# A change to a kernel

A Trainium2 kernel in Tile. Each change is traced through the code before it is run; then its result is given, and at the end why.

## The inputs

From the reference program:

~~~python
kernel_name = 'mk_seq_postln_d1_jaxref_r4_feef26'
_drawn_inputs = setup_inputs
def setup_inputs(seed: int=0):
    np.random.seed(seed)
    _w = jnp.asarray
    def _L0_attn_setup():
        import jax, jax.numpy as jnp
        import numpy as np
        B, N, C = (8, 1024, 256)
        key = jax.random.key(seed)
        k1, k2, k3 = jax.random.split(key, 3)
        x = jax.random.normal(k1, (B, N, C), dtype=jnp.float32)
        w_qkv = jax.random.normal(k2, (3 * C, C), dtype=jnp.float32) * C ** (-0.5)
        w_conv1 = jax.random.normal(k3, (C,), dtype=jnp.float32) * C ** (-0.5)
        return {'x': x, 'w_qkv': w_qkv, 'w_conv1': w_conv1}
    _L0_attn_in = _L0_attn_setup()
    def _L0_ffn_setup():
        import jax, jax.numpy as jnp
        import numpy as np
        D = 256
        H = 192
        E = 8
        K = 2
        NS = 2
        ROUTE_SCALE = 1.0
        def _gated_mlp(x, w1, w2):
            h = x @ w1.T
            y, g = jnp.split(h, 2, axis=-1)
            return y * jax.nn.silu(g) @ w2.T
        key = jax.random.key(seed)
        ks = jax.random.split(key, 6)
        s = 0.02
        return {'x': jax.random.normal(ks[0], (2, 256, D), jnp.float32), 'gate_w': jax.random.normal(ks[1], (E, D), jnp.float32) * s, 'W1': jax.random.normal(ks[2], (E, 2 * H, D), jnp.float32) * s, 'W2': jax.random.normal(ks[3], (E, D, H), jnp.float32) * s, 'Ws1': jax.random.normal(ks[4], (2 * NS * H, D), jnp.float32) * s, 'Ws2': jax.random.normal(ks[5], (D, NS * H), jnp.float32) * s}
    _L0_ffn_in = _L0_ffn_setup()
    _d = {'L0_attn_x': _L0_attn_in['x'], 'L0_attn_w_qkv': _L0_attn_in['w_qkv'], 'L0_attn_w_conv1': _L0_attn_in['w_conv1'], 'L0_ffn_gate_w': _L0_ffn_in['gate_w'], 'L0_ffn_W1': _L0_ffn_in['W1'], 'L0_ffn_W2': _L0_ffn_in['W2'], 'L0_ffn_Ws1': _L0_ffn_in['Ws1'], 'L0_ffn_Ws2': _L0_ffn_in['Ws2']}
    _x0 = _d['L0_attn_x']
    _d['L0_attn_x'] = jax.random.normal(jax.random.fold_in(jax.random.key(seed), 1), (2, 2048, 256), dtype=_x0.dtype)
    del _x0
    return _d
def setup_inputs(seed=0):
    import zlib
    import numpy as np
    out = dict(_drawn_inputs(seed))
    spreads = {}
    factors = {'L0_ffn_gate_w': 8.0,
     'L0_ffn_W1': 8.0,
     'L0_ffn_W2': 8.0,
     'L0_ffn_Ws1': 2.875,
     'L0_ffn_Ws2': 2.794}
    for name, (base, spread) in spreads.items():
        noise = np.random.default_rng([zlib.crc32(name.encode()), seed]).standard_normal(out[name].shape)
        drawn = base * np.exp(spread * noise) if base else spread * noise
        out[name] = jnp.asarray(drawn.astype(out[name].dtype))
    for name, factor in factors.items():
        out[name] = (out[name] * factor).astype(out[name].dtype)
    return out
~~~

## The kernel

This version passes the check below. Lines that stand in the diff are not repeated here, as marked.

~~~python
from contextlib import ExitStack
import concourse.bass as bass
import concourse.tile as tile
from concourse import mybir
from concourse.bass import IndirectOffsetOnAxis, ds
from concourse._compat import with_exitstack
F32 = mybir.dt.float32
F32R = mybir.dt.float32r
F16 = mybir.dt.float16
I32 = mybir.dt.int32
AF = mybir.ActivationFunctionType
ALU = mybir.AluOpType
AX = mybir.AxisListType
PSUM = bass.MemoryType.PSUM
DRAM = bass.MemoryType.DRAM
P = 128
D = 256
E = 8
H = 192
HS = 384
NBATCH = 2
TPB = 16
NT = NBATCH * TPB
T = NT * P
# ... lines 25 to 66 stand in the diff
    G.affine_select(out=ident, in_=onesf, pattern=[[-1, P]], compare_op=ALU.is_equal,
                    fill=0.0, base=0, channel_multiplier=1)
    ones16 = cst.tile([P, P], F16, name="ones16")
    G.memset(ones16, 1.0)
# ... lines 71 to 192 stand in the diff
        V.tensor_scalar(y.bitcast(I32), v.bitcast(I32), 1, None, ALU.logical_shift_right)
        V.tensor_scalar(y.bitcast(I32), y.bitcast(I32), -1, 0x5F3759DF, ALU.mult, ALU.add)
        for _ in range(3):
# ... lines 196 to 399 stand in the diff
    def l1(b):
        if b % 4 == 0:
            _, vs = nc.values_load_multi_w_load_instructions(
                bexp[0:1, b:b + 4], engines=[mybir.EngineType.PE], min_val=0, max_val=E - 1,
                skip_runtime_bounds_check_because="counted on chip over the 8 experts")
            for j in range(4):
# ... lines 406 to 431 stand in the diff
        st["A", b] = (A, Lo, wb)
    def l2(b):
        A, Lo, wb = st.pop(("A", b))
# ... lines 435 to 453 stand in the diff
            ta(b - 1)
        if 0 <= b + 2 < NBLK:
# ... lines 456 to 496 stand in the diff
    from concourse.bass_utils import run_bass_kernel_spmd
    g = {k: np.asarray(v) for k, v in inputs.items()}
    wqkv = g["L0_attn_w_qkv"]
    arrays = {
        "x": g["L0_attn_x"].reshape(T, D),
        "wq": wqkv[0:D],
        "wkT": wqkv[D:2 * D].T,
        "wv": wqkv[2 * D:3 * D],
        "wvT": wqkv[2 * D:3 * D].T,
        "wc": g["L0_attn_w_conv1"],
        "gwT": g["L0_ffn_gate_w"].T,
        "w1T": g["L0_ffn_W1"].transpose(0, 2, 1),
        "w2T": g["L0_ffn_W2"].transpose(0, 2, 1),
        "ws1T": g["L0_ffn_Ws1"].T,
        "ws2T": g["L0_ffn_Ws2"].T,
    }
    arrays = {k: np.ascontiguousarray(v) for k, v in arrays.items()}
    nc = bacc.Bacc("TRN2", target_bir_lowering=False, num_devices=1)
    args = [nc.dram_tensor(k, v.shape, mybir.dt.from_np(v.dtype), kind="ExternalInput").ap()
            for k, v in arrays.items()]
    res = nc.dram_tensor("res", (T, D), F32, kind="ExternalOutput").ap()
    with tile.TileContext(nc) as tc:
        moe_block(tc, *args, res)
    r = run_bass_kernel_spmd(nc, [arrays], core_ids=[0])
    return r.results[0]["res"].reshape(NBATCH, TPB * P, D)
~~~

## The check

Each version is built for the chip and then run in the instruction-level simulator with its race detector on. The run must end, and the outputs must be finite and agree with the reference within bounds. A version can fail by a data race, a semaphore race, a deadlock, NaN or inf, wrong values, a read of memory that it has not written, or a refusal by the build. The simulator fills memory that was never written with NaN and refuses most reads of bytes that still belong to an earlier tile. Tile gives a tile its slot at its first write; tiles of one tag take their slots in the order in which the code first writes them, while other ready work may be reordered; a deadlock over slots is found when the kernel is built.

## Change 1, to the kernel above

~~~diff
--- before.py
+++ after.py
@@ -25,42 +25,54 @@
 NBLK = (2 * T + E * (P - 1)) // P
 NBC = 72
 XW = D + E
-PRE = 5
-MAGIC = 12582912.0
+RND = 12582912.0
+G4 = 4
+GN = 8
+PRE = 10
+MID = (12, 36)
+NACC = 2
 @with_exitstack
 def moe_block(ctx, tc, x, wq, wkT, wv, wvT, wc, gwT, w1T, w2T, ws1T, ws2T, out):
     nc = tc.nc
     V, S, G, TE, SY = nc.vector, nc.scalar, nc.gpsimd, nc.tensor, nc.sync
     cst = ctx.enter_context(tc.tile_pool(name="cst", bufs=1))
     wts = ctx.enter_context(tc.tile_pool(name="wts", bufs=1))
-    rows = ctx.enter_context(tc.tile_pool(name="rows", bufs=33))
-    xTp = ctx.enter_context(tc.tile_pool(name="xTp", bufs=6))
-    small = ctx.enter_context(tc.tile_pool(name="small", bufs=4))
+    rows = ctx.enter_context(tc.tile_pool(name="rows", bufs=1))
+    small = ctx.enter_context(tc.tile_pool(name="small", bufs=2))
     dram = ctx.enter_context(tc.tile_pool(name="dram", bufs=1, space=DRAM))
     ps = ctx.enter_context(tc.tile_pool(name="ps", bufs=2, space=PSUM))
-    def psum(shape, tag, bufs):
-        return ps.tile(shape, F32, tag=tag, name=tag, bufs=bufs)
+    shp = ctx.enter_context(tc.tile_pool(name="shp", bufs=1))
+    def psum(shape, tag):
+        return ps.tile(shape, F32, tag=tag, name=tag, bufs={"t": 2, "h": 3, "y": 2, "i": 1}[tag])
     x1d = dram.tile([T + P, XW], F32, name="x1d")
-    ysd = dram.tile([NBLK * P, D], F32, name="ysd")
-    xr = [rows.tile([P, XW], F32, tag="row", name=f"x{i}") for i in range(NT)]
+    accd = [dram.tile([T + P, D], F32, name=f"acc{k}") for k in range(NACC)]
+    rt_ctx = ExitStack()
+    rt = rt_ctx.enter_context(tc.tile_pool(name="rt", bufs=1))
     pre_ctx = ExitStack()
     pre = pre_ctx.enter_context(tc.tile_pool(name="pre", bufs=1))
-    def load_w(src, name):
-        t = pre.tile([P, 2, D], F32, name=name)
-        SY.dma_start(out=t, in_=src.rearrange("(c p) d -> p c d", p=P))
+    xr = [rows.tile([P, XW], F32, name=f"x{i}") for i in range(NT)]
+    W1 = wts.tile([P, E, 2, 2, 2 * H], F32R, name="W1")
+    W2 = wts.tile([P, E, 4, D], F32R, name="W2")
+    Ws1 = wts.tile([P, 2, 2, 2 * HS], F32R, name="Ws1")
+    Ws2 = wts.tile([P, 3, 2, D], F32R, name="Ws2")
+    def load_x(i):
+        SY.dma_start(out=xr[i][:, 0:D], in_=x[i * P:(i + 1) * P, :])
+    def load_w(src, name, n=D):
+        t = pre.tile([P, 2, n], F32, name=name)
+        SY.dma_start(out=t[:, :, 0:D], in_=src.rearrange("(c p) d -> p c d", p=P))
         return t
     wq_s = load_w(wq, "wq_s")
     wc_s = pre.tile([P, 2], F32, name="wc_s")
     SY.dma_start(out=wc_s, in_=wc.rearrange("(c p) -> p c", p=P))
     for i in range(TPB):
-        (SY if i % 2 else S).dma_start(out=xr[i][:, 0:D], in_=x[i * P:(i + 1) * P, :])
+        load_x(i)
     wkT_s = load_w(wkT, "wkT_s")
     wv_s = load_w(wv, "wv_s")
-    wvT_s = load_w(wvT, "wvT_s")
-    for i in range(TPB, NT):
-        (SY if i % 2 else S).dma_start(out=xr[i][:, 0:D], in_=x[i * P:(i + 1) * P, :])
+    wvT_s = load_w(wvT, "wvT_s", XW)
     gw_s = cst.tile([P, 2, E], F32, name="gw_s")
     SY.dma_start(out=gw_s, in_=gwT.rearrange("(c p) e -> p c e", p=P))
+    for i in range(TPB, NT):
+        load_x(i)
     onesf = cst.tile([P, P], F32, name="onesf")
     G.memset(onesf, 1.0)
     ident = cst.tile([P, P], F32, name="ident")
@@ -71,122 +83,166 @@
     tri16 = cst.tile([P, P], F16, name="tri16")
     G.affine_select(out=tri16, in_=ones16, pattern=[[1, P]], compare_op=ALU.is_gt,
                     fill=0.0, base=0, channel_multiplier=-1)
+    kw = dict(channel_multiplier=0, allow_small_or_imprecise_dtypes=True)
     iop = cst.tile([P, P], F16, name="iop")
-    G.iota(iop, pattern=[[1, P]], base=0, channel_multiplier=0, allow_small_or_imprecise_dtypes=True)
+    G.iota(iop, pattern=[[1, P]], base=0, **kw)
     iob = cst.tile([P, NBC], F32, name="iob")
-    G.iota(iob, pattern=[[1, NBC]], base=0, channel_multiplier=0, allow_small_or_imprecise_dtypes=True)
+    G.iota(iob, pattern=[[1, NBC]], base=0, **kw)
     iob16 = cst.tile([P, NBC], F16, name="iob16")
-    G.iota(iob16, pattern=[[1, NBC]], base=0, channel_multiplier=0, allow_small_or_imprecise_dtypes=True)
+    G.iota(iob16, pattern=[[1, NBC]], base=0, **kw)
     ioe = cst.tile([P, E], F32, name="ioe")
-    G.iota(ioe, pattern=[[-1, E]], base=E, channel_multiplier=0, allow_small_or_imprecise_dtypes=True)
-    tid = cst.tile([P, TPB], F32, name="tid")
-    G.iota(tid, pattern=[[P, TPB]], base=1, channel_multiplier=1, allow_small_or_imprecise_dtypes=True)
+    G.iota(ioe, pattern=[[1, E]], base=0, **kw)
+    ior = cst.tile([P, E], F32, name="ior")
+    G.iota(ior, pattern=[[-1, E]], base=E, **kw)
+    kw["channel_multiplier"] = 1
+    tid16 = rt.tile([P, TPB, NBC], F16, name="tid16")
+    G.iota(tid16, pattern=[[P, TPB], [0, NBC]], base=1, **kw)
     padc = cst.tile([P, 1], F32, name="padc")
-    G.iota(padc, pattern=[[0, 1]], base=T + 1, channel_multiplier=1, allow_small_or_imprecise_dtypes=True)
-    zrow = rows.tile([P, XW], F32, tag="row", name="zrow")
+    G.iota(padc, pattern=[[0, 1]], base=T + 1, **kw)
+    azs = [pre.tile([P, TPB, 32], F32, name=f"azs{k}") for k in range(2)]
+    for t in azs:
+        G.memset(t, 0.0)
+    gwp = cst.tile([P, 2, 32], F32, name="gwp")
+    G.memset(gwp, 0.0)
+    G.tensor_copy(gwp[:, :, 0:E], gw_s)
+    zrow = pre.tile([P, XW], F32, name="zrow")
     G.memset(zrow, 0.0)
-    SY.dma_start(out=x1d[T:T + P, :], in_=zrow)
-    W1 = wts.tile([P, E, 2, 2, 2 * H], F32R, name="W1")
-    W2 = wts.tile([P, E, 4, D], F32R, name="W2")
-    Ws1 = wts.tile([P, 2, 2, 2 * HS], F32R, name="Ws1")
-    Ws2 = wts.tile([P, 3, 2, D], F32R, name="Ws2")
     stg_ctx = ExitStack()
     stg = stg_ctx.enter_context(tc.tile_pool(name="stg", bufs=2))
     def split(dst_hi, dst_lo, raw):
         S.copy(dst_hi, raw)
         G.tensor_tensor(dst_lo, raw, dst_hi.bitcast(F32), ALU.subtract)
-    for c in range(2):
-        r = stg.tile([P, 2 * HS], F32, tag="stg", name="r1")
-        SY.dma_start(out=r, in_=ws1T[c * P:(c + 1) * P, :])
-        split(Ws1[:, c, 0, :], Ws1[:, c, 1, :], r)
-    r = stg.tile([P, 3, D], F32, tag="stg", name="r2")
-    SY.dma_start(out=r, in_=ws2T.rearrange("(c p) d -> p c d", p=P))
-    split(Ws2[:, :, 0, :], Ws2[:, :, 1, :], r)
-    for e in range(E):
-        r = stg.tile([P, 2, 2 * H], F32, tag="stg", name="r3")
-        SY.dma_start(out=r, in_=w1T[e].rearrange("(c p) h -> p c h", p=P))
-        split(W1[:, e, :, 0, :], W1[:, e, :, 1, :], r)
-    for e in range(E):
+    def wload_shared():
+        for c in range(2):
+            for h in range(2):
+                o = slice(h * HS, (h + 1) * HS)
+                r = stg.tile([P, HS], F32, tag="stg", name="r1")
+                SY.dma_start(out=r, in_=ws1T[c * P:(c + 1) * P, o])
+                split(Ws1[:, c, 0, o], Ws1[:, c, 1, o], r)
+        for c in range(3):
+            r = stg.tile([P, D], F32, tag="stg", name="r2")
+            SY.dma_start(out=r, in_=ws2T[c * P:(c + 1) * P, :])
+            split(Ws2[:, c, 0, :], Ws2[:, c, 1, :], r)
+    def wload(e):
+        for c in range(2):
+            r = stg.tile([P, 2 * H], F32, tag="stg", name="r3")
+            SY.dma_start(out=r, in_=w1T[e, c * P:(c + 1) * P, :])
+            split(W1[:, e, c, 0, :], W1[:, e, c, 1, :], r)
         r = stg.tile([P, 2, D], F32, tag="stg", name="r4")
         SY.dma_start(out=r[:, 0, :], in_=w2T[e, 0:P, :])
         SY.dma_start(out=r[0:64, 1, :], in_=w2T[e, P:H, :])
         SY.dma_start(out=r[64:P, 1, :], in_=w2T[e, P:H, :])
         split(W2[:, e, 0:4:2, :], W2[:, e, 1:4:2, :], r)
-    acol = pre.tile([P, NT], F32, name="acol")
-    tok = pre.tile([P, NT], F32, name="tok")
-    avb = [pre.tile([P, D], F32, name=f"avb{b}") for b in range(NBATCH)]
+    tok = cst.tile([P, NT], F32, name="tok")
+    nmean = cst.tile([P, NT], F32, name="nmean")
+    rstd = cst.tile([P, NT], F32, name="rstd")
+    avb = [cst.tile([P, XW], F32, name=f"avb{b}") for b in range(NBATCH)]
+    xg = cst.tile([P, NT, E], F32, name="xg")
+    sgb = cst.tile([P, E], F32, name="sgb")
     def bcast_rows(col, wmat, dst):
-        pt = psum([P, D], "y", 2)
+        n = dst.shape[1]
+        pt = psum([P, n], "y")
         for c in range(2):
             TE.matmul(pt, col[:, c:c + 1].to_broadcast([P, P]), wmat[:, c, :], start=c == 0, stop=c == 1)
         S.copy(dst, pt)
     ub = pre.tile([P, D], F32, name="ub")
     bcast_rows(wc_s, wq_s, ub)
+    def gate_folds():
+        for c in range(2):
+            pt = psum([P, E], "y")
+            for k in range(2):
+                TE.matmul(pt, wv_s[:, k, c * P:(c + 1) * P], gw_s[:, k, :], start=k == 0, stop=k == 1)
+            V.tensor_copy(wvT_s[:, c, D:XW], pt)
+        pt = psum([P, E], "y")
+        for k in range(2):
+            TE.matmul(pt, onesf, gw_s[:, k, :], start=k == 0, stop=k == 1)
+        V.tensor_copy(sgb, pt)
     def dot(i, vec, dst):
-        junk = pre.tile([P, D], F32, tag="junk", name="junk", bufs=2)
+        junk = pre.tile([P, D], F32, tag="junk", name="junk", bufs=1)
         V.scalar_tensor_tensor(junk, xr[i][:, 0:D], 1.0, vec, ALU.mult, ALU.mult, accum_out=dst)
-    def wsum(b, col, dst, scale):
-        pt = [psum([P, 1], "h", 2) for _ in range(2)]
+    def wsum(b, az, dst, scale):
+        pt = psum([P, D], "h")
+        for r in range(TPB // G4):
+            for j in range(G4):
+                k = r * G4 + j
+                TE.matmul(pt[32 * j:32 * j + 32, :], az[:, k, :], xr[b * TPB + k][:, 0:D],
+                          start=r == 0, stop=r == TPB // G4 - 1, tile_position=(0, 32 * j))
+        sp = pre.tile([P, D], F32, tag="wsp", name="wsp")
+        S.copy(sp, pt)
+        pc = psum([P, 2], "y")
+        for c in range(2):
+            TE.matmul(pc[:, c:c + 1], sp[:, c * P:(c + 1) * P], onesf[:, 0:1], start=True, stop=True)
+        V.tensor_scalar(dst, pc, scale, None, ALU.mult)
+    def attention(b):
+        az = azs[0]
         for k in range(TPB):
-            i = b * TPB + k
-            for c in range(2):
-                TE.matmul(pt[c], xr[i][:, c * P:(c + 1) * P], col[:, k:k + 1], start=k == 0, stop=k == TPB - 1)
-        for c in range(2):
-            V.tensor_scalar(dst[:, c:c + 1], pt[c], scale, None, ALU.mult)
-    def attention(b):
-        a = acol[:, b * TPB:(b + 1) * TPB]
-        for k in range(TPB):
-            dot(b * TPB + k, ub, a[:, k:k + 1])
-        s = pre.tile([P, 2], F32, name=f"s{b}")
-        wsum(b, a, s, 1.0 / 16.0)
-        kq = psum([1, D], "y", 2)
+            dot(b * TPB + k, ub, az[:, k, 0:1])
+        a = az[:, :, 0]
+        tk = tok[:, b * TPB:(b + 1) * TPB]
+        V.tensor_tensor(tk, a, a, ALU.subtract)
+        s = small.tile([P, 2], F32, tag="s", name="s")
+        wsum(b, az, s, 1.0 / 16.0)
+        kq = psum([1, D], "y")
         for c in range(2):
             TE.matmul(kq, s[:, c:c + 1], wkT_s[:, c, :], start=c == 0, stop=c == 1)
         m = small.tile([1, 1], F32, tag="m", name="m")
-        V.reduce_max(m, kq, axis=AX.X)
-        V.tensor_scalar(m, m, -1.0, None, ALU.mult)
+        V.reduce_max(m, kq, axis=AX.X, negate=True)
         pr = pre.tile([1, D], F32, tag="pr", name="pr")
         sm = small.tile([1, 1], F32, tag="sm", name="sm")
         S.activation(pr, kq, AF.Exp, bias=m, scale=1.0, accum_out=sm)
         V.reciprocal(sm, sm)
-        pc_p = psum([P, 2], "y", 2)
+        pc_p = psum([P, 2], "y")
         for c in range(2):
             TE.matmul(pc_p[:, c:c + 1], pr[:, c * P:(c + 1) * P], sm, start=True, stop=True)
         pc = small.tile([P, 2], F32, tag="pc", name="pc")
         V.tensor_copy(pc, pc_p)
         rb = pre.tile([P, D], F32, tag="rb", name="rb")
         bcast_rows(pc, wv_s, rb)
-        bc = pre.tile([P, TPB], F32, tag="bc", name="bc")
+        bc = small.tile([P, TPB], F32, tag="bc", name="bc")
         for k in range(TPB):
             dot(b * TPB + k, rb, bc[:, k:k + 1])
         mx = small.tile([P, 1], F32, tag="mx", name="mx")
         V.reduce_max(mx, bc, axis=AX.X)
-        mt = psum([1, P], "y", 2)
+        mt = psum([1, P], "y")
         TE.transpose(mt, mx, ident)
         m1 = small.tile([1, 1], F32, tag="m", name="m1")
-        V.reduce_max(m1, mt, axis=AX.X)
-        mb = psum([P, 1], "y", 2)
+        V.reduce_max(m1, mt, axis=AX.X, negate=True)
+        mb = psum([P, 1], "y")
         TE.matmul(mb, onesf[0:1, :], m1, start=True, stop=True)
         nm = small.tile([P, 1], F32, tag="nm", name="nm")
-        V.tensor_scalar(nm, mb, -1.0, None, ALU.mult)
-        pe = pre.tile([P, TPB], F32, tag="pe", name="pe")
+        V.tensor_copy(nm, mb)
         ss = small.tile([P, 1], F32, tag="ss", name="ss")
-        S.activation(pe, bc, AF.Exp, bias=nm, scale=1.0, accum_out=ss)
-        tb = psum([P, 1], "y", 2)
+        S.activation(azs[1][:, :, 0], bc, AF.Exp, bias=nm, scale=1.0, accum_out=ss)
+        S.activation(tk, tk, AF.Exp)
+        tb = psum([P, 1], "y")
         TE.matmul(tb, onesf, ss, start=True, stop=True)
         ri = small.tile([P, 1], F32, tag="ri", name="ri")
         V.reciprocal(ri, tb)
         tv = small.tile([P, 2], F32, tag="tv", name="tv")
-        wsum(b, pe, tv, ri)
+        wsum(b, azs[1], tv, ri)
         bcast_rows(tv, wvT_s, avb[b])
-        tk = tok[:, b * TPB:(b + 1) * TPB]
-        V.tensor_tensor(tk, a, a, ALU.subtract)
-        S.activation(tk, tk, AF.Exp)
         te = small.tile([P, TPB], F32, tag="te", name="te")
         V.reciprocal(te, tk)
         V.tensor_tensor(tk, tk, te, ALU.mult)
-    def rsqrt(v, n):
-        y = small.tile([P, n], F32, tag="rs_y", name="rs_y")
+    def gate_x(g):
+        xT = pre.tile([P, 2, G4, P], F32, tag="xT", name="xT", bufs=1)
+        for h in range(2):
+            pt = psum([P, 2, 2, P], "t")
+            for k in range(2):
+                for c in range(2):
+                    TE.transpose(pt[:, c, k, :], xr[g * G4 + 2 * h + k][:, c * P:(c + 1) * P], ident)
+            S.copy(xT[:, :, 2 * h:2 * h + 2, :], pt)
+        pt = psum([P, P], "h")
+        for c in range(2):
+            for j in range(G4):
+                TE.matmul(pt[32 * j:32 * j + 32, :], gwp[:, c, :], xT[:, c, j, :], start=c == 0, stop=c == 1,
+                          tile_position=(0, 32 * j))
+        lt = pre.tile([P, P], F32, tag="lt", name="lt", bufs=2)
+        S.copy(lt, pt)
+        pl = psum([P, G4, 32], "t")
+        TE.transpose(pl.rearrange("p a b -> p (a b)"), lt, ident)
+        V.tensor_copy(xg[:, g * G4:(g + 1) * G4, :], pl[:, :, 0:E])
+    def rsqrt_to(y, v, n):
         q = small.tile([P, n], F32, tag="rs_q", name="rs_q")
         h = small.tile([P, n], F32, tag="rs_h", name="rs_h")
         V.tensor_scalar(h, v, -0.5, None, ALU.mult)
@@ -196,204 +252,230 @@
             V.tensor_tensor(q, y, y, ALU.mult)
             V.tensor_tensor(q, q, h, ALU.mult)
             V.scalar_tensor_tensor(y, q, 1.5, y, ALU.add, ALU.mult)
-        return y
-    GN = 4
-    def normalize(tiles, sums, dsts):
+    def stats(tiles, sums, nm, rs):
         n = len(tiles)
-        nmean = small.tile([P, n], F32, tag="nmean", name="nmean")
-        V.tensor_scalar(nmean, sums, -1.0 / D, None, ALU.mult)
+        V.tensor_scalar(nm, sums, -1.0 / D, None, ALU.mult)
         sq = small.tile([P, n], F32, tag="sq", name="sq")
         for j in range(n):
-            jk = small.tile([P, D], F32, tag="jk", name="jk", bufs=2)
-            S.activation(jk, tiles[j], AF.Square, bias=nmean[:, j:j + 1], scale=1.0, accum_out=sq[:, j:j + 1])
+            jk = small.tile([P, D], F32, tag="jk", name="jk")
+            S.activation(jk, tiles[j], AF.Square, bias=nm[:, j:j + 1], scale=1.0, accum_out=sq[:, j:j + 1])
         v = small.tile([P, n], F32, tag="var", name="var")
         V.tensor_scalar(v, sq, 1.0 / D, 1e-5, ALU.mult, ALU.add)
-        y = rsqrt(v, n)
-        for j in range(n):
-            V.tensor_scalar(dsts[j], tiles[j], nmean[:, j:j + 1], y[:, j:j + 1], ALU.add, ALU.mult)
+        rsqrt_to(rs, v, n)
     def ln1(i0):
         sums = small.tile([P, GN], F32, tag="sums", name="sums")
         tl = [xr[i0 + j][:, 0:D] for j in range(GN)]
         for j in range(GN):
             i = i0 + j
-            V.scalar_tensor_tensor(tl[j], avb[i // TPB], tok[:, i:i + 1], tl[j], ALU.mult, ALU.add,
+            V.scalar_tensor_tensor(tl[j], avb[i // TPB][:, 0:D], tok[:, i:i + 1], tl[j], ALU.mult, ALU.add,
                                    accum_out=sums[:, j:j + 1])
-        normalize(tl, sums, tl)
-    xT = [None] * (NT // 2)
-    xTd = {}
-    lg = psum([P, NT, E], "lg", 1)
-    def gate(j):
-        pt = psum([P, 2, 2, P], "t", 2)
+        nm, rs = nmean[:, i0:i0 + GN], rstd[:, i0:i0 + GN]
+        stats(tl, sums, nm, rs)
+        for j in range(GN):
+            G.tensor_scalar(tl[j], tl[j], nm[:, j:j + 1], rs[:, j:j + 1], ALU.add, ALU.mult)
+    NB8 = [P, TPB, E]
+    def t3(t):
+        return t.unsqueeze(2).to_broadcast(NB8)
+    def e3(t):
+        return t.unsqueeze(1).to_broadcast(NB8)
+    oh = [[rt.tile(NB8, F32, name=f"oh{b}{k}") for k in range(2)] for b in range(NBATCH)]
+    cnt = [rt.tile([P, E], F32, name=f"cnt{b}") for b in range(NBATCH)]
+    fdt = [rt.tile([P, 2, TPB], F32, name=f"fd{b}") for b in range(NBATCH)]
+    Pt = {}
+    spt = [rt.tile([P, 2, TPB], F16, name=f"sp{b}") for b in range(NBATCH)]
+    onesv = rt.tile([P, P], F32, name="onesv")
+    G.memset(onesv, 1.0)
+    def tmp(name, shape=None, dt=F32):
+        return rt.tile(shape or NB8, dt, tag=name, name=name)
+    def onehot_p(b, k):
+        Pt[b, k] = rt.tile([P, TPB, P], F16, tag="Pt", name="Pt", bufs=3)
+        V.tensor_tensor(Pt[b, k], iop.unsqueeze(1).to_broadcast([P, TPB, P]),
+                        spt[b][:, k, :].unsqueeze(2).to_broadcast([P, TPB, P]), ALU.is_equal)
+    def route(b):
+        sl = slice(b * TPB, (b + 1) * TPB)
+        L = xg[:, sl, :]
+        t1 = tmp("t1")
+        V.tensor_tensor(t1, t3(tok[:, sl]), e3(avb[b][:, D:XW]), ALU.mult)
+        V.tensor_tensor(L, L, t1, ALU.add)
+        V.tensor_tensor(t1, t3(nmean[:, sl]), e3(sgb), ALU.mult)
+        V.tensor_tensor(L, L, t1, ALU.add)
+        V.tensor_tensor(L, L, t3(rstd[:, sl]), ALU.mult)
+        L2 = tmp("L2")
+        m1 = tmp("m1", [P, TPB])
+        mk = tmp("mk", [P, TPB])
+        kx = tmp("kx", [P, TPB])
+        for k in range(2):
+            src, m = (L, m1) if k == 0 else (L2, mk)
+            V.reduce_max(m, src, axis=AX.X)
+            V.tensor_tensor(t1, src, t3(m), ALU.is_equal)
+            V.tensor_tensor(t1, t1, e3(ior), ALU.mult)
+            V.reduce_max(kx, t1, axis=AX.X)
+            V.tensor_tensor(oh[b][k], t1, t3(kx), ALU.is_equal)
+            if k == 0:
+                V.scalar_tensor_tensor(L2, oh[b][0], -3.0e38, L, ALU.mult, ALU.add)
+        M = tmp("M")
+        V.tensor_tensor(M, oh[b][0], oh[b][1], ALU.add)
+        M16 = tmp("M16", [P, E, TPB], F16)
+        V.tensor_copy(M16.rearrange("p e t -> p t e"), M)
+        Mf = M16.rearrange("p e t -> p (e t)")
+        tr = psum([P, 2, E, TPB], "h")
+        TE.matmul(tr[:, 0].rearrange("p e t -> p (e t)"), ones16, Mf, start=True, stop=True)
+        TE.matmul(tr[:, 1].rearrange("p e t -> p (e t)"), tri16, Mf, start=True, stop=True)
+        C = tmp("C", [P, E, TPB])
+        V.tensor_tensor_scan(C.rearrange("p e t -> p (e t)"), onesv, tr[:, 0].rearrange("p e t -> p (e t)"),
+                             0.0, ALU.mult, ALU.add)
+        cp = tmp("cp", [P, E])
+        V.memset(cp[:, 0:1], 0.0)
+        V.tensor_copy(cp[:, 1:E], C[:, 0:E - 1, TPB - 1])
+        V.tensor_tensor(cnt[b], C[:, :, TPB - 1], cp, ALU.subtract)
+        if b:
+            V.tensor_tensor(cp, cp, cnt[0], ALU.subtract)
+        V.tensor_tensor(C, C, tr[:, 0], ALU.subtract)
+        V.tensor_tensor(C, C, tr[:, 1], ALU.add)
+        V.tensor_tensor(C, C, cp.unsqueeze(2).to_broadcast([P, E, TPB]), ALU.subtract)
+        pos = tmp("pos", [P, 2, TPB])
+        for k in range(2):
+            V.tensor_tensor(t1, oh[b][k], C.rearrange("p e t -> p t e"), ALU.mult)
+            V.reduce_sum(pos[:, k, :], t1, axis=AX.X)
+        fd = fdt[b]
+        V.tensor_scalar(fd, pos, 1.0 / P, -127.0 / 256.0, ALU.mult, ALU.add)
+        V.tensor_scalar(fd, fd, RND, -RND, ALU.add, ALU.add)
+        V.scalar_tensor_tensor(spt[b], fd, -float(P), pos, ALU.mult, ALU.add)
+        if b == 0:
+            for k in range(2):
+                onehot_p(b, k)
+        V.tensor_tensor(t1, L, t3(m1), ALU.subtract)
+        S.activation(t1, t1, AF.Exp)
+        V.reduce_sum(kx, t1, axis=AX.X)
+        V.reciprocal(kx, kx)
+        V.tensor_tensor(M, M, t3(kx), ALU.mult)
+        for i in range(TPB):
+            r = xr[b * TPB + i]
+            G.tensor_tensor(r[:, D:XW], t1[:, i, :], M[:, i, :], ALU.mult)
+            SY.dma_start(out=x1d[(b * TPB + i) * P:(b * TPB + i + 1) * P, :], in_=r)
+    be = cst.tile([P, NBC], F32, name="be")
+    bexp = cst.tile([P, NBC], I32, name="bexp")
+    idx = cst.tile([P, NBC], I32, name="idx")
+    def blocks():
+        nb = tmp("nb", [P, E])
+        V.tensor_tensor(nb, cnt[0], cnt[1], ALU.add)
+        V.tensor_scalar(nb, nb, 1.0 / P, 127.0 / 128.0 - 127.0 / 256.0, ALU.mult, ALU.add)
+        V.tensor_scalar(nb, nb, RND, -RND, ALU.add, ALU.add)
+        bs = tmp("bs", [P, E])
+        V.tensor_tensor_scan(bs, onesv[:, 0:E], nb, 0.0, ALU.mult, ALU.add)
+        V.tensor_tensor(bs, bs, nb, ALU.subtract)
+        ix = psum([P, 2, NBC], "i")
+        for b in range(NBATCH):
+            n = 0
+            for k in range(2):
+                if b:
+                    onehot_p(b, k)
+                t1 = tmp("t1")
+                kx = tmp("kx", [P, TPB])
+                V.tensor_tensor(t1, oh[b][k], e3(bs), ALU.mult)
+                V.reduce_sum(kx, t1, axis=AX.X)
+                sd = tmp("sd", [P, TPB], F16)
+                V.tensor_tensor(sd, kx, fdt[b][:, k, :], ALU.add)
+                Bt = rt.tile([P, TPB, NBC], F16, tag="Bt", name="Bt", bufs=2)
+                V.tensor_tensor(Bt, iob16.unsqueeze(1).to_broadcast([P, TPB, NBC]),
+                                sd.unsqueeze(2).to_broadcast([P, TPB, NBC]), ALU.is_equal)
+                V.tensor_tensor(Bt, Bt, tid16, ALU.mult)
+                for i in range(TPB):
+                    TE.matmul(ix[:, b, :], Pt[b, k][:, i, :], Bt[:, i, :], start=n == 0, stop=n == 2 * TPB - 1)
+                    n += 1
+        i1 = tmp("i1", [P, NBC])
+        i2 = tmp("i2", [P, NBC])
+        V.tensor_scalar(i1, ix[:, 1, :], 0.0, float(T // 2), ALU.is_gt, ALU.mult)
+        V.tensor_tensor(i1, i1, ix[:, 0, :], ALU.add)
+        V.tensor_tensor(i1, i1, ix[:, 1, :], ALU.add)
+        V.tensor_scalar(i2, i1, 0.0, padc, ALU.is_equal, ALU.mult)
+        V.scalar_tensor_tensor(idx, i2, -1.0, i1, ALU.add, ALU.add)
+        ge = rt.tile([P, NBC, E], F32, tag="Bt", name="ge", bufs=2)
+        V.tensor_tensor(ge, iob.unsqueeze(2).to_broadcast([P, NBC, E]),
+                        bs.unsqueeze(1).to_broadcast([P, NBC, E]), ALU.is_ge)
+        V.reduce_sum(be, ge, axis=AX.X)
+        V.tensor_scalar(be, be, -1.0, None, ALU.add)
+        V.tensor_copy(bexp, be)
+    attention(0)
+    gate_folds()
+    for g in range(TPB // G4):
+        gate_x(g)
+    wload_shared()
+    attention(1)
+    for g in range(TPB // G4, NT // G4):
+        gate_x(g)
+    SY.dma_start(out=x1d[T:T + P, :], in_=zrow)
+    for k in range(NACC):
+        for i in range(0, NT + 1, 3):
+            SY.dma_start(out=accd[k][i * P:(i + 3) * P, :].rearrange("(a p) d -> p a d", p=P),
+                         in_=zrow[:, 0:D].unsqueeze(1).to_broadcast([P, 3, D]))
+    for e in range(E):
+        wload(e)
+    for b in range(NBATCH):
+        for g in range(TPB // GN):
+            ln1(b * TPB + g * GN)
+        route(b)
+    stg_ctx.close()
+    pre_ctx.close()
+    blocks()
+    def shared(j):
+        pt = psum([P, 2, 2, P], "t")
         for k in range(2):
             for c in range(2):
                 TE.transpose(pt[:, c, k, :], xr[2 * j + k][:, c * P:(c + 1) * P], ident)
-        xT[j] = xTp.tile([P, 2, 2, P], F32, tag="xT", name=f"xT{j}")
-        S.copy(xT[j], pt)
-        if j >= PRE:
-            xTd[j] = dram.tile([P, 4 * P], F32, name=f"xTd{j}")
-            SY.dma_start(out=xTd[j], in_=xT[j].rearrange("p c k t -> p (c k t)"))
-        for k in range(2):
-            for c in range(2):
-                TE.matmul(lg[:, 2 * j + k, :], xT[j][:, c, k, :], gw_s[:, c, :], start=c == 0, stop=c == 1)
-    for b in range(NBATCH):
-        attention(b)
-        for g in range(TPB // GN):
-            ln1(b * TPB + g * GN)
-            for j in range(GN // 2):
-                gate((b * TPB + g * GN) // 2 + j)
-    stg_ctx.close()
-    pre_ctx.close()
-    work = ctx.enter_context(tc.tile_pool(name="work", bufs=2))
-    rt_ctx = ExitStack()
-    rt = rt_ctx.enter_context(tc.tile_pool(name="rt", bufs=1))
-    oi_sl = cst.tile([P, 2, NT], I32, name="slots")
-    ohb = cst.tile([P, NBC, E], F32, name="ohb")
-    bexp = cst.tile([P, NBC], I32, name="bexp")
-    idx = cst.tile([P, NBC], I32, name="idx")
-    def big(name):
-        return rt.tile([P, NT, E], F32, name=name)
-    def bc3(t):
-        return t.unsqueeze(2).to_broadcast([P, NT, E])
-    L = big("L")
-    V.tensor_copy(L, lg)
-    ebc = ioe.unsqueeze(1).to_broadcast([P, NT, E])
-    t1 = big("t1")
-    L2 = big("L2")
-    oh = [big("oh0"), big("oh1")]
-    mxs = [rt.tile([P, NT], F32, name=f"mx{k}") for k in range(2)]
-    kx = rt.tile([P, NT], F32, name="kx")
-    for k in range(2):
-        src = L if k == 0 else L2
-        V.reduce_max(mxs[k], src, axis=AX.X)
-        V.tensor_tensor(t1, src, bc3(mxs[k]), ALU.is_equal)
-        V.tensor_tensor(t1, t1, ebc, ALU.mult)
-        V.reduce_max(kx, t1, axis=AX.X)
-        V.tensor_tensor(oh[k], t1, bc3(kx), ALU.is_equal)
-        if k == 0:
-            V.scalar_tensor_tensor(L2, oh[0], -3.0e38, L, ALU.mult, ALU.add)
-    M16 = rt.tile([P, NT, E], F16, name="M16")
-    V.tensor_tensor(M16, oh[0], oh[1], ALU.add)
-    Mv = M16.rearrange("p t e -> p e t")
-    rk = psum([P, E, NT], "h", 2)
-    tt = psum([P, E, NT], "h", 2)
-    TE.matmul(tt, ones16, Mv, start=True, stop=True)
-    TE.matmul(rk, tri16, Mv, start=True, stop=True)
-    Cs = rt.tile([P, E, NT], F32, name="Cs")
-    onesv = rt.tile([P, E * NT], F32, name="onesv")
-    G.memset(onesv, 1.0)
-    V.tensor_tensor_scan(Cs.rearrange("p e t -> p (e t)"), onesv, tt.rearrange("p e t -> p (e t)"), 0.0, ALU.mult, ALU.add)
-    cp = rt.tile([P, E], F32, name="cp")
-    V.memset(cp, 0.0)
-    V.tensor_copy(cp[:, 1:E], Cs[:, 0:E - 1, NT - 1])
-    nb = rt.tile([P, E], F32, name="nb")
-    V.tensor_tensor(nb, Cs[:, :, NT - 1], cp, ALU.subtract)
-    V.tensor_scalar(nb, nb, 1.0 / P, 127.0 / 128.0 - 127.0 / 256.0, ALU.mult, ALU.add)
-    V.tensor_scalar(nb, nb, MAGIC, -MAGIC, ALU.add, ALU.add)
-    bs = rt.tile([P, E], F32, name="bs")
-    V.tensor_tensor_scan(bs, onesv[:, 0:E], nb, 0.0, ALU.mult, ALU.add)
-    V.tensor_tensor(bs, bs, nb, ALU.subtract)
-    of = rt.tile([P, E], F32, name="of")
-    V.scalar_tensor_tensor(of, bs, float(P), cp, ALU.mult, ALU.subtract)
-    V.tensor_tensor(Cs, Cs, tt, ALU.subtract)
-    V.tensor_tensor(Cs, Cs, rk, ALU.add)
-    V.tensor_tensor(Cs, Cs, of.unsqueeze(2).to_broadcast([P, E, NT]), ALU.add)
-    sl = rt.tile([P, 2, NT], F32, name="sl")
-    for k in range(2):
-        V.tensor_tensor(t1, oh[k], Cs.rearrange("p e t -> p t e"), ALU.mult)
-        V.reduce_sum(sl[:, k, :], t1, axis=AX.X)
-    V.tensor_copy(oi_sl, sl)
-    sd = rt.tile([P, 2, NT], F32, name="sd")
-    V.tensor_scalar(sd, sl, 1.0 / P, -127.0 / 256.0, ALU.mult, ALU.add)
-    V.tensor_scalar(sd, sd, MAGIC, -MAGIC, ALU.add, ALU.add)
-    sp = rt.tile([P, 2, NT], F32, name="sp")
-    V.scalar_tensor_tensor(sp, sd, -float(P), sl, ALU.mult, ALU.add)
-    ix = [psum([P, NBC], "y", 2) for _ in range(2)]
-    for hf in range(2):
-        for n, (k, j) in enumerate((k, j) for j in range(TPB) for k in range(2)):
-            i = hf * TPB + j
-            po = rt.tile([P, P], F16, tag="po", name="po", bufs=4)
-            V.tensor_scalar(po, iop, sp[:, k, i:i + 1], None, ALU.is_equal)
-            bo = rt.tile([P, NBC], F16, tag="bo", name="bo", bufs=4)
-            V.tensor_scalar(bo, iob16, sd[:, k, i:i + 1], tid[:, j:j + 1], ALU.is_equal, ALU.mult)
-            TE.matmul(ix[hf], po, bo, start=n == 0, stop=n == 2 * TPB - 1)
-    i1 = rt.tile([P, NBC], F32, name="i1")
-    i2 = rt.tile([P, NBC], F32, name="i2")
-    V.tensor_scalar(i1, ix[1], 0.0, float(T // 2), ALU.is_gt, ALU.mult)
-    V.tensor_tensor(i1, i1, ix[0], ALU.add)
-    V.tensor_tensor(i1, i1, ix[1], ALU.add)
-    V.tensor_scalar(i2, i1, 0.0, padc, ALU.is_equal, ALU.mult)
-    V.scalar_tensor_tensor(idx, i2, -1.0, i1, ALU.add, ALU.add)
-    ge = rt.tile([P, NBC, E], F32, name="ge")
-    V.tensor_tensor(ge, iob.unsqueeze(2).to_broadcast([P, NBC, E]), bs.unsqueeze(1).to_broadcast([P, NBC, E]), ALU.is_ge)
-    be = rt.tile([P, NBC], F32, name="be")
-    V.reduce_sum(be, ge, axis=AX.X)
-    V.tensor_scalar(bexp, be, -1.0, None, ALU.add)
-    V.tensor_copy(ohb[:, :, E - 1], ge[:, :, E - 1])
-    V.tensor_tensor(ohb[:, :, 0:E - 1], ge[:, :, 0:E - 1], ge[:, :, 1:E], ALU.subtract)
-    V.tensor_tensor(t1, L, bc3(mxs[0]), ALU.subtract)
-    S.activation(t1, t1, AF.Exp)
-    V.reduce_sum(kx, t1, axis=AX.X)
-    V.reciprocal(kx, kx)
-    V.tensor_tensor(t1, t1, bc3(kx), ALU.mult)
-    V.tensor_tensor(L2, oh[0], oh[1], ALU.add)
-    for i in range(NT):
-        G.tensor_tensor(xr[i][:, D:XW], t1[:, i, :], L2[:, i, :], ALU.mult)
-        SY.dma_start(out=x1d[i * P:(i + 1) * P, :], in_=xr[i])
-    rt_ctx.close()
-    def shared(j, zf):
-        if j >= PRE:
-            xT[j] = xTp.tile([P, 2, 2, P], F32, tag="xT", name=f"xR{j}")
-            SY.dma_start(out=xT[j].rearrange("p c k t -> p (c k t)"), in_=xTd[j])
-        src = xT[j].rearrange("p c k t -> p c (k t)")
-        hi = work.tile([P, 2, 2 * P], F32R, tag="shx", name="shx", bufs=1)
-        lo = work.tile([P, 2, 2 * P], F32R, tag="slx", name="slx", bufs=1)
-        S.copy(hi, src)
-        V.tensor_tensor(lo, src, hi.bitcast(F32), ALU.subtract)
-        ah = work.tile([P, 3, 2 * P], F32R, tag="ah", name="ah", bufs=1)
-        al = work.tile([P, 3, 2 * P], F32R, tag="al", name="al", bufs=1)
+        pf = pt.rearrange("p c k t -> p c (k t)")
+        hi = shp.tile([P, 2, 2 * P], F32R, tag="shx", name="shx")
+        lo = shp.tile([P, 2, 2 * P], F32R, tag="slx", name="slx")
+        S.copy(hi, pf)
+        V.tensor_tensor(lo, pf, hi.bitcast(F32), ALU.subtract)
+        ah = shp.tile([P, 3, 2 * P], F32R, tag="ah", name="ah")
+        al = shp.tile([P, 3, 2 * P], F32R, tag="al", name="al")
         for q in range(3):
-            pt = psum([P, 2, 2 * P], "h", 2)
-            for s in range(2):
+            ph = psum([P, 2, 2 * P], "h")
+            for s in (1, 0):
                 n = 0
                 for c in range(2):
                     for l, w in ((hi, 0), (lo, 0), (hi, 1)):
                         o = s * HS + q * P
-                        TE.matmul(pt[:, s, :], Ws1[:, c, w, o:o + P], l[:, c, :], start=n == 0, stop=n == 5)
+                        TE.matmul(ph[:, s, :], Ws1[:, c, w, o:o + P], l[:, c, :], start=n == 0, stop=n == 5)
                         n += 1
-            sg = work.tile([P, 2 * P], F32, tag="ssg", name="ssg")
-            S.activation(sg, pt[:, 1, :], AF.Silu)
-            ac = work.tile([P, 2 * P], F32, tag="sac", name="sac")
-            V.tensor_tensor(ac, pt[:, 0, :], sg, ALU.mult)
+            sg = shp.tile([P, 2 * P], F32, tag="ssg", name="ssg", bufs=2)
+            S.activation(sg, ph[:, 1, :], AF.Silu)
+            ac = shp.tile([P, 2 * P], F32, tag="sac", name="sac", bufs=2)
+            V.tensor_tensor(ac, ph[:, 0, :], sg, ALU.mult)
             S.copy(ah[:, q, :], ac)
-            V.tensor_tensor(al[:, q, :], ac, ah[:, q, :].bitcast(F32), ALU.subtract)
+            (G if j < PRE else V).tensor_tensor(al[:, q, :], ac, ah[:, q, :].bitcast(F32), ALU.subtract)
         for k in range(2):
-            z = psum([P, D], "y", 2)
+            z = psum([P, D], "y")
             n = 0
             for q in range(3):
                 for l, w in ((ah, 0), (al, 0), (ah, 1)):
                     TE.matmul(z, l[:, q, k * P:(k + 1) * P], Ws2[:, q, w, :], start=n == 0, stop=n == 8)
                     n += 1
-            zf(2 * j + k, z)
-    def add_x(i, z):
-        V.tensor_tensor(xr[i][:, 0:D], z, xr[i][:, 0:D], ALU.add)
+            xi = xr[2 * j + k][:, 0:D]
+            V.tensor_tensor(xi, z, xi, ALU.add)
+    nxt = 0
     for j in range(PRE):
-        shared(j, add_x)
+        shared(j)
+    rt_ctx.close()
+    rp = ctx.enter_context(tc.tile_pool(name="rp", bufs=2))
+    nxt = PRE
     st = {}
     def gather(b):
-        xg = rows.tile([P, XW], F32, tag="row", name="xg")
-        G.indirect_dma_start(out=xg, out_offset=None, in_=x1d,
+        xgt = rp.tile([P, XW], F32, tag="xg", name="xg", bufs=5)
+        G.indirect_dma_start(out=xgt, out_offset=None, in_=x1d,
                              in_offset=IndirectOffsetOnAxis(ap=idx[:, b:b + 1], axis=0))
-        st["xg", b] = xg
+        st["xg", b] = xgt
     def tx(b):
-        xg = st.pop(("xg", b))
+        xgt = st.pop(("xg", b))
         wj = small.tile([P, E], F32, tag="wj", name="wj")
         wb = small.tile([P, 1], F32, tag="wb", name="wb", bufs=8)
-        V.scalar_tensor_tensor(wj, xg[:, D:XW], 1.0, ohb[:, b, :], ALU.mult, ALU.mult, accum_out=wb)
-        pt = psum([P, 2, P], "t", 2)
-        for c in range(2):
-            TE.transpose(pt[:, c, :], xg[:, c * P:(c + 1) * P], ident)
-        hi = work.tile([P, 2, P], F32R, tag="xhi", name="xhi", bufs=3)
-        lo = work.tile([P, 2, P], F32R, tag="xlo", name="xlo", bufs=3)
+        V.scalar_tensor_tensor(wj, ioe, be[:, b:b + 1], xgt[:, D:XW], ALU.is_equal, ALU.mult, accum_out=wb)
+        pt = psum([P, 2, P], "t")
+        for c in range(2):
+            TE.transpose(pt[:, c, :], xgt[:, c * P:(c + 1) * P], ident)
+        hi = rp.tile([P, 2, P], F32R, tag="xhi", name="xhi", bufs=3)
+        lo = rp.tile([P, 2, P], F32R, tag="xlo", name="xlo", bufs=3)
         S.copy(hi, pt)
         V.tensor_tensor(lo, pt, hi.bitcast(F32), ALU.subtract)
         st["x", b] = (hi, lo, wb)
@@ -406,26 +488,26 @@
                 st["e", b + j] = vs[j]
         e = st["e", b]
         hi, lo, wb = st.pop(("x", b))
-        pt = psum([P, 2 * H], "h", 2)
+        pt = psum([P, 2 * H], "h")
         n = 0
         for c in range(2):
             for l, w in ((hi, 0), (lo, 0), (hi, 1)):
                 TE.matmul(pt, l[:, c, :], W1[:, ds(e, 1), c, w, :].rearrange("p a h -> p (a h)"),
                           start=n == 0, stop=n == 5)
                 n += 1
-        sg = work.tile([P, H], F32, tag="rsg", name="rsg")
+        sg = rp.tile([P, H], F32, tag="rsg", name="rsg")
         S.activation(sg, pt[:, H:2 * H], AF.Silu)
-        ac = work.tile([P, 2 * P], F32, tag="rac", name="rac")
+        ac = rp.tile([P, 2 * P], F32, tag="rac", name="rac")
         V.tensor_tensor(ac[:, 0:H], pt[:, 0:H], sg, ALU.mult)
         V.tensor_copy(ac[:, H:2 * P], ac[:, P:H])
         st["a", b] = (ac, wb)
     def ta(b):
         ac, wb = st.pop(("a", b))
-        pt = psum([P, 2, P], "t", 2)
+        pt = psum([P, 2, P], "t")
         TE.transpose(pt[:, 0, :], ac[:, 0:P], ident)
         TE.transpose(pt[:, 1, :], ac[:, P:2 * P], ident)
-        A = work.tile([P, 2, P], F32R, tag="A", name="A")
-        Lo = work.tile([P, P], F32R, tag="Lo", name="Lo")
+        A = rp.tile([P, 2, P], F32R, tag="A", name="A")
+        Lo = rp.tile([P, P], F32R, tag="Lo", name="Lo")
         S.copy(A, pt)
         V.tensor_tensor(Lo, pt[:, 0, :], A[:, 0, :].bitcast(F32), ALU.subtract)
         V.tensor_tensor(A[64:P, 1, :], pt[64:P, 1, :], A[64:P, 1, :].bitcast(F32), ALU.subtract)
@@ -435,19 +517,23 @@
         e = st.pop(("e", b))
         def w(q, p1=P):
             return W2[0:p1, ds(e, 1), q, :].rearrange("p a d -> p (a d)")
-        y = psum([P, D], "y", 2)
+        y = psum([P, D], "y")
         TE.matmul(y, A[:, 0, :], w(0), start=True, stop=False)
         TE.matmul(y, Lo, w(0), start=False, stop=False)
         TE.matmul(y, A[:, 0, :], w(1), start=False, stop=False)
         TE.matmul(y, A[:, 1, :], w(2), start=False, stop=False)
         TE.matmul(y, A[0:64, 1, :], w(3, 64), start=False, stop=True)
-        ys = work.tile([P, D], F32, tag="ys", name="ys", bufs=3)
+        ys = rp.tile([P, D], F32, tag="ys", name="ys", bufs=4)
         S.activation(ys, y, AF.Copy, scale=wb)
-        SY.dma_start(out=ysd[b * P:(b + 1) * P, :], in_=ys)
-    for s in range(NBLK + 8):
+        st["y", b] = ys
+    def scatter(b):
+        ys = st.pop(("y", b))
+        G.indirect_dma_start(out=accd[b % NACC], out_offset=IndirectOffsetOnAxis(ap=idx[:, b:b + 1], axis=0),
+                             in_=ys, in_offset=None, compute_op=ALU.add)
+    for s in range(NBLK + 9):
         if s < NBLK:
             gather(s)
-        b = s - 5
+        b = s - 4
         if 0 <= b < NBLK:
             l1(b)
         if 0 <= b - 1 < NBLK:
@@ -456,41 +542,33 @@
             tx(b + 2)
         if 0 <= b - 2 < NBLK:
             l2(b - 2)
-    acc = {}
-    for i in range(NT):
-        if i < 2 * PRE:
-            acc[i] = xr[i]
-        else:
-            acc[i] = rows.tile([P, XW], F32, tag="row", name=f"acc{i}")
-    GB = 8
-    def combine(g):
-        for i in range(g * GB, (g + 1) * GB):
-            if i >= 2 * PRE:
-                SY.dma_start(out=acc[i][:, 0:D], in_=x1d[i * P:(i + 1) * P, 0:D])
-        for k in range(2):
-            for i in range(g * GB, (g + 1) * GB):
-                G.indirect_dma_start(out=acc[i][:, 0:D], out_offset=None, in_=ysd,
-                                     in_offset=IndirectOffsetOnAxis(ap=oi_sl[:, k, i:i + 1], axis=0),
-                                     compute_op=ALU.add)
-    def finish(tiles, sums):
-        tl = [acc[i][:, 0:D] for i in tiles]
-        normalize(tl, sums, tl)
-        for i, o in zip(tiles, tl):
-            SY.dma_start(out=out[i * P:(i + 1) * P, :], in_=o)
-    for g in range(NT // GB):
-        combine(g)
-    for j in range(PRE):
-        sums = small.tile([P, 2], F32, tag="sums", name="sums2")
-        for k in range(2):
-            V.reduce_sum(sums[:, k:k + 1], acc[2 * j + k][:, 0:D], axis=AX.X)
-        finish([2 * j, 2 * j + 1], sums)
-    for j in range(PRE, NT // 2):
-        sums = small.tile([P, 2], F32, tag="sums", name="sums3")
-        def zf(i, z, sums=sums):
-            V.scalar_tensor_tensor(acc[i][:, 0:D], z, 1.0, acc[i][:, 0:D], ALU.mult, ALU.add,
-                                   accum_out=sums[:, i % 2:i % 2 + 1])
-        shared(j, zf)
-        finish([2 * j, 2 * j + 1], sums)
+        if 0 <= b - 4 < NBLK:
+            scatter(b - 4)
+        if s in MID:
+            shared(nxt)
+            nxt += 1
+    while nxt < NT // 2:
+        shared(nxt)
+        nxt += 1
+    GL = 4
+    for g in range(NT // GL):
+        tl = [xr[g * GL + j][:, 0:D] for j in range(GL)]
+        ab = []
+        for k in range(NACC):
+            t = rp.tile([P, GL, D], F32, tag=f"ld{k}", name=f"ld{k}")
+            SY.dma_start(out=t, in_=accd[k][g * GL * P:(g + 1) * GL * P, :].rearrange("(a p) d -> p a d", p=P))
+            ab.append(t)
+        sums = small.tile([P, GL], F32, tag="sums", name="sums2")
+        for j in range(GL):
+            V.tensor_tensor(tl[j], tl[j], ab[0][:, j, :], ALU.add)
+            V.scalar_tensor_tensor(tl[j], tl[j], 1.0, ab[1][:, j, :], ALU.mult, ALU.add, accum_out=sums[:, j:j + 1])
+        nm = small.tile([P, GL], F32, tag="nm2", name="nm2")
+        rs = small.tile([P, GL], F32, tag="rs2", name="rs2")
+        stats(tl, sums, nm, rs)
+        for j in range(GL):
+            i = g * GL + j
+            G.tensor_scalar(tl[j], tl[j], nm[:, j:j + 1], rs[:, j:j + 1], ALU.add, ALU.mult)
+            SY.dma_start(out=out[i * P:(i + 1) * P, :], in_=tl[j])
 def kernel(**inputs):
     import numpy as np
     import concourse.bacc as bacc
~~~

### Trace

1. Hunks in order.
   - Constants: `PRE = 10`, `MID`, `NACC`, `GN = 8`.
   - Pools: `rows` bufs=1, `small` bufs=2, new `shp`, `rt`, `rp`; PSUM tags t 2, h 3, y 2, i 1. `ysd` becomes two `accd` DRAM accumulators.
   - Loads: `load_w` takes a width `n` but writes only `0:D`; `wvT_s` gets width XW.
   - Constants tiles: `tid16`, `azs`, `gwp`, `zrow`, `ior`. Weight staging moves into functions.
   - Attention: `bcast_rows` takes its width from `dst`; `avb` becomes [P, XW]; new `gate_folds`, quadrant `wsum`, `gate_x`.
   - `ln1` and `stats`; per-batch `route`; `blocks`; `shared` reads transposes from PSUM.
   - Routed loop: gate weight chosen by `be`, accumulating `scatter`, tail reads `accd`.

2. PSUM banks: 2+3+2+1 = 8. The widest tiles, `[P, 2, 2, P]` and `[P, 2, 2 * P]`, are 512 fp32, which is 2 KiB and one bank. `ix` is 144 fp32. This fits the eight banks.

3. SBUF at the widest point, with stg, pre and rt all open, in bytes with 32-byte rounding.
   - cst 7072; wts 49152+32768+12288+6144 = 100352; rows 32 × 1056 = 33792.
   - small 3648; shp 2048+2048+3072+3072+2048+2048 = 14336.
   - rt 25536, of which `Pt` is 12288 and `Bt` 4608.
   - pre 23680; stg 4096.
   - Total 212512. The Trainium skill gives about 208 KiB usable. The sum leaves only about 300 bytes, so by this count it fits. `rp` needs 38560 after rt, pre and stg give back 53312.

4. Does `wsum` clobber its own accumulation? For j = 0..3 it writes `pt[32 * j:32 * j + 32, :]`, with `start=r == 0`. The Trainium skill's PSUM page clears has_written bits per bank and 32-partition quadrant, so the four groups are independent. Columns 1 to 31 of `az` come from `G.memset(t, 0.0)`, and column 0 from `dot`. The ones matmul then sums the four live rows. `gate_x` uses the same arrangement with `gwp`, whose padding is also memset. Both are sound.

5. `ix` holds two groups in one bank. b=0 runs n = 0..31 to completion before b=1's n=0 clears the bits; clearing leaves the data. b=0 has no further matmul, so its sums stay.

6. Where are `wvT_s` columns 256..263 written? The tile comes from `wvT_s = load_w(wvT, "wvT_s", XW)`, shape [P, 2, 264]. The load is `SY.dma_start(out=t[:, :, 0:D], ...)`, columns 0..255 only. The other writer is `V.tensor_copy(wvT_s[:, c, D:XW], pt)` inside `gate_folds`. No memset touches the tile.

7. Who reads them? `attention(b)` calls `bcast_rows(tv, wvT_s, avb[b])` near its end. There `n = dst.shape[1]` is 264, since `avb` is `cst.tile([P, XW], ...)`, and the matmul's moving operand is `wmat[:, c, :]`, all 264 columns for c = 0 and 1. So every call to `attention` reads columns 256..263.

8. In which order do the calls stand? The main sequence is `attention(0)`, then `gate_folds()`, then `gate_x` for four groups, `wload_shared()`, `attention(1)`. No earlier call of `gate_folds` appears; before `attention(0)` comes only `bcast_rows(wc_s, wq_s, ub)`, which reads 256 columns of another tile. Thus for b=0 the read precedes the write in program order.

9. Could scheduling put the fold first? Dependencies are recorded in traced order. For these bytes the read by the batch-0 matmul comes first and the VectorE copy second, which is a write-after-read: the copy must wait for the matmul. Reordering cannot rescue it; the tracked edge fixes the wrong order. `pre` is opened on fresh space, so the eight columns are unwritten bytes holding the NaN fill.

10. Where does it travel? The matmul puts NaN in `pt` columns 256..263, `S.copy(dst, pt)` puts it in `avb[0][:, 256:264]`, and `route(0)` adds `t3(tok[:, sl]) * e3(avb[b][:, D:XW])` into `L`. Logits of all batch-0 tokens would be NaN. Batch 1 reads after the fold, and its logits are sound. The first event is the read itself.

11. Remaining places, briefly. Routing: `pos` for batch 1 has `cnt[0]` added through `cp - cnt[0]`, and `cnt[b]` is taken before that subtraction; the round at 1/128 and -127/256 gives floor for remainders 0 and 127. `tid16` reaches 2048, exact in F16. These close.

12. `Pt` has three slots: (0,0), (0,1), (1,0) take them, and (1,1) waits for (0,0), whose matmuls come earlier in code. `ge` reuses tag `Bt` at 72 × 8 × 4 = 2304 bytes, equal to 16 × 72 × 2. No slot cycle appears.

13. `accd` zeroing runs i = 0, 3, ..., 30, the last slice ending at 33 × P = T + P, the full height. Padding indices are T + p, inside the tile and distinct by partition, and a token appears once per expert block, so each scatter has unique destinations. Accumulates into the same `accd` tile, b and b+2, conflict on a tracked DRAM tile, and the Trainium skill's demand for a completion wait is met by that dependency.

14. Weighing: the space sum is tight but fits, and the routing and scatter arithmetic holds. The read of `wvT_s[:, c, 256:264]` in `attention(0)` before `gate_folds()` is certain on every schedule. The forecast is a read of never-written memory, with NaN in batch-0 logits as its consequence if the run went on.

Verdict before the run: it reads memory that it has not written, or goes out of bounds (chance of passing: 4 in 100).

### Result

The version read memory that it had not written, or went out of bounds.

~~~text
RuntimeError: Attempt to read data for sbuf tensor wvT_s_144 (id: 46) accessed memory that's partially uninitialized
~~~

## Trying a fix

Steps 6 to 9 already found this fault. The message names `wvT_s_144`, partially uninitialized: columns 256..263 of `wvT_s`, still unwritten when `attention(0)` reads them. A repair must place the `gate_folds()` writes before that first read, and swapping the two calls does so.

~~~diff
--- before.py
+++ after.py
@@ -397,6 +397,6 @@
         V.tensor_scalar(be, be, -1.0, None, ALU.add)
         V.tensor_copy(bexp, be)
+    gate_folds()
     attention(0)
-    gate_folds()
     for g in range(TPB // G4):
         gate_x(g)
~~~

Both `c` slices of columns 256..263 are now written before either call of `attention`, so the tracked edge becomes a read after a write. The fold needs only `wv_s`, `gw_s` and `onesf`, all written earlier in the code. Its three `y` tiles are each released after one copy, and no space is added. What remains is a numerical or ordering fault in routing or scatter that the first stop hid; their arithmetic holds on reading, so a pass is likelier. Chance of passing: 84 in 100.

The patched version passed the check.

The pass confirms that, with the new call order, no read was refused and the outputs agree; it was not run on a chip. The patch cures the fault. It gives up the place of the fold behind `attention(0)`: its matmuls now come ahead of that call's in program order. The call could also stand inside `attention`, for `b == 0`, just before `bcast_rows(tv, wvT_s, avb[b])`.

## Why change 1 failed

The rule that decides it, from the check's statement and the message: a plain matmul's read of SBUF bytes that nothing has written yet is refused. Before the change, `load_w` and `bcast_rows` both had width D, so the load filled every column that the matmul read, and no helper's place in the order mattered.

A chip would be harmed (not run): by the code, sums over whatever bytes lay there, weighted by `tv`, would enter `avb[0][:, D:XW]`, and `route(0)` adds them, scaled by `tok`, to batch 0's logits.

The trace in hindsight. The forecast was right, by the real cause. Steps 6 to 8 decided it, and step 9 closed the escape through reordering.

Step 1 is false in "new `shp`, `rt`, `rp`": the kernel before the change already had an `rt` pool, opened after `pre_ctx.close()`; the change opens it earlier. Step 4 is incomplete in "column 0 from `dot`": that holds for `azs[0]`, while column 0 of `azs[1]` is written by `S.activation(azs[1][:, :, 0], bc, AF.Exp, ...)`; its conclusion stands. The other numbers recount: 7072 + 100352 + 33792 + 3648 + 14336 + 25536 + 23680 + 4096 = 212512, and `rp` is 38560.

The run got past the build, which settles the doubt over the tight space in step 3. The patched version keeps the same tiles and pools and passed the check, so steps 4, 5 and 11 to 13 raised no fault there.

To carry over. When a change widens a tile beyond what its load fills and leaves the extra columns to a helper, find the first reader of any of those columns and check that the helper's write comes before it in program order. Dependency tracking keeps the traced order of read and write; it does not correct it.
